# A change to a kernel

A Trainium2 kernel in Tile. Each change is traced through the code before it is run; then its result is given, and at the end why.

## The inputs

The reference program's inputs, by name, type and shape:

~~~text
L0_attn_x: float32 [4, 512, 256]
L0_attn_Wq_down: float32 [256, 48]
L0_attn_q_norm_w: float32 [48]
L0_attn_Wq_up: float32 [48, 2048]
L0_attn_Wq_rope: float32 [256, 1024]
L0_attn_Wkv_down: float32 [256, 64]
L0_attn_kv_norm_w: float32 [64]
L0_attn_Wk_up: float32 [64, 2048]
L0_attn_Wv_up: float32 [64, 2048]
L0_attn_Wk_rope: float32 [256, 1024]
L0_attn_Wout: float32 [2048, 256]
L0_ffn_gate_w: float32 [16, 256]
L0_ffn_W1: float32 [16, 176, 256]
L0_ffn_W2: float32 [16, 256, 176]
L0_ffn_W3: float32 [16, 176, 256]
L0_ffn_Ws1: float32 [352, 256]
L0_ffn_Ws2: float32 [256, 352]
L0_ffn_Ws3: float32 [352, 256]
L0_c: float32 [4, 256]
L0_wmod: float32 [256, 1536]
~~~

## The kernel

This version passes the check below. Parts that the changes do not touch are left out, as marked.

~~~python
from collections import deque
from contextlib import ExitStack
import numpy as np
import concourse.bass as bass
import concourse.tile as tile
from concourse import mybir
from concourse.bass import ts
from concourse.masks import make_identity
from concourse._compat import with_exitstack
F32 = mybir.dt.float32
I32 = mybir.dt.int32
AF = mybir.ActivationFunctionType
# ... lines 13 to 15 left out
DRAM = bass.MemoryType.DRAM
P = 128
B, S, D = 4, 512, 256
NT = S // P
KD = D // P
H, HD, RD = 16, 128, 64
NPAIR = H // 2
DQ, DKV = 48, 64
E, I = 16, 176
NG, TOPG, TOPK = 4, 2, 4
SH = 2 * I
NB = B * NT
T = B * S
# ... lines 29 to 31 left out
CAP = T + P
XS = E * CAP + P
NTILE = (T * TOPK + E * (P - 1)) // P
EARLY = -((E * (P - 1) - (T - S) * TOPK) // P)
ROW = D + 2
# ... lines 37 to 46 left out
def adaln_block(ctx: ExitStack, tc: tile.TileContext, a: dict):
    nc = tc.nc
    const = ctx.enter_context(tc.tile_pool(name="const", bufs=1))
    ident = const.tile([P, P], F32, name="ident")
    make_identity(nc, ident)
    x = const.tile([P, B * NT, D], F32, name="x")
    gw = const.tile([P, KD, E], F32, name="gw")
    before = const.tile([P, E, E], F32, name="before")
    tri = const.tile([P, P], F32, name="tri")
    ones = const.tile([P, P], F32, name="ones")
    kth = const.tile([P, TOPK, E], F32, name="kth")
    first = const.tile([P, E], F32, name="first")
    number = const.tile([P, 1], F32, name="number")
    dest = const.tile([P, NB, TOPK], I32, name="dest")
    modT = const.tile([P, 4, B], F32, name="modT")
# ... lines 62 to 64 left out
    dram = ctx.enter_context(tc.tile_pool(name="dram", bufs=1, space=DRAM))
    xs = dram.tile([XS, ROW], F32, name="xs")
    ys = dram.tile([T * TOPK, D], F32, name="ys")
    modd = dram.tile([B, 4, D], F32, name="modd")
    h2d = dram.tile([B, P, KD, S], F32, name="h2d")
    tabs = [dram.tile([n, 2], I32, name=f"tab{i}") for i, n in enumerate((EARLY, NTILE - EARLY))]
    used = dram.tile([1, E], I32, name="used")
    rdd = dram.tile([B * NPAIR, 2 * NT, P], F32, name="rdd")
    fill = const.tile([P, ROW], F32, name="fill")
    taken = const.tile([P, E], F32, name="taken")
    psum = ctx.enter_context(tc.tile_pool(name="psum", bufs=2, space=PSUM))
    one = ctx.enter_context(tc.tile_pool(name="one", bufs=1))
    mw0 = ctx.enter_context(tc.tile_pool(name="mw0", bufs=MW[0]))
    x_dram = a["x"].rearrange("b (t p) d -> p (b t) d", p=P)
    out_dram = a["out"].rearrange("b (t p) d -> p (b t) d", p=P)
    def rsqrt(out, var, n):
        nc.gpsimd.tensor_tensor(out, var, half[:, 0:n], ALU.pow)
    def norm(pool, b, name, tag, out):
        st = pool.tile([P, NT, 6], F32, tag="st", name=f"st_{name}")
        mv = pool.tile([P, NT, 2], F32, tag="mv", name=f"mv_{name}")
# ... lines 85 to 91 stand in the diff
        rs = pool.tile([P, NT], F32, tag="rs", name=f"rs_{name}")
        rsqrt(rs, ve, NT)
        nb = pool.tile([P, NT], F32, tag="nb", name=f"nb_{name}")
        xn = pool.tile([P, NT, D], F32, tag=tag, name=f"xn_{name}")
        out.append(xn)
        yield
        nc.vector.scalar_tensor_tensor(nb, mv[:, :, 0], -1.0, rs, ALU.mult, ALU.mult)
        for t in range(NT):
            nc.scalar.activation(
                xn[:, t, :], x[:, b * NT + t, :], AF.Identity, bias=nb[:, t : t + 1], scale=rs[:, t : t + 1]
# ... lines 102 to 105 left out
    rows = {}
    def spread(b):
        rows[b] = one.tile([P, 3, D], F32, tag="rows", name=f"rows_{b}")
        nc.sync.dma_start(rows[b], modd[b : b + 1, 0:3, :].to_broadcast([P, 3, D]))
    def rank(name, s, n, out):
        r = one.tile([P, NT, n], F32, tag="rk", name=f"rk_{name}")
        out.append(r)
        for t in range(0, NT, 2):
            shape = [P, 2, n, n]
            sj = s[:, t : t + 2].unsqueeze(2).to_broadcast(shape)
            si = s[:, t : t + 2].unsqueeze(3).to_broadcast(shape)
# ... lines 117 to 132 stand in the diff
            nc.vector.tensor_reduce(r[:, t : t + 2], gr, AX.X, ALU.add)
            yield
    def route(b):
        xn = []
        yield from norm(one, b, f"f{b}", "xn", xn)
        xn = xn[0]
        h2T = one.tile([P, KD, S], F32, tag="h2T", name=f"h2T_{b}")
        engine = nc.gpsimd if b < B - 1 else nc.vector
        for t in range(NT):
            engine.tensor_tensor(xn[:, t, :], xn[:, t, :], rows[b][:, 2, :], ALU.mult)
            engine.tensor_tensor(xn[:, t, :], xn[:, t, :], rows[b][:, 1, :], ALU.add)
            if b == B - 1 or t % 2:
                yield
        for k in range(KD):
            pt = psum.tile([P, S], F32, tag="st", bufs=4, name=f"pf_{b}_{k}")
            for t in range(NT):
                nc.tensor.transpose(pt[:, ts(t, P)], xn[:, t, ts(k, P)], ident)
            yield
            nc.scalar.copy(h2T[:, k, :], pt)
        nc.sync.dma_start(h2d[b], h2T)
        yield
        pg = psum.tile([P, NT, E], F32, tag="st", bufs=4, name=f"pgate_{b}")
        for t in range(NT):
            for k in range(KD):
                nc.tensor.matmul(
                    pg[:, t, :], h2T[:, k, ts(t, P)], gw[:, k, :],
                    start=(k == 0), stop=(k == KD - 1),
                )
        yield
        s = one.tile([P, NT, E], F32, tag="s", name=f"s_{b}")
        if b < B - 1:
            nc.scalar.activation(s, pg, AF.Exp, scale=-1.0)
            nc.vector.tensor_scalar(s, s, 1.0, None, ALU.add)
            nc.vector.reciprocal(s, s)
        else:
            nc.scalar.activation(s, pg, AF.Sigmoid)
        yield
        gs = one.tile([P, NT, NG], F32, tag="gs", name=f"gs_{b}")
        nc.vector.tensor_reduce(gs, s.rearrange("p t (g e) -> p t g e", g=NG), AX.X, ALU.max)
        gm = []
        yield from rank(f"g{b}", gs, NG, gm)
        gm = gm[0]
        nc.vector.tensor_scalar(gm, gm, float(TOPG), None, ALU.is_lt)
        ms = one.tile([P, NT, E], F32, tag="ms", name=f"ms_{b}")
        nc.vector.tensor_tensor(
            ms.rearrange("p t (g e) -> p t g e", g=NG),
            s.rearrange("p t (g e) -> p t g e", g=NG),
            gm.unsqueeze(3).to_broadcast([P, NT, NG, E // NG]), ALU.mult,
# ... lines 181 to 183 left out
        r = r[0]
        sel = one.tile([P, NT, E], F32, tag="sel", name=f"sel_{b}")
        nc.vector.tensor_scalar(sel, r, float(TOPK), None, ALU.is_lt)
        upto = one.tile([P, NT + 1, E], F32, tag="upto", name=f"upto_{b}")
        nc.vector.tensor_copy(upto[:, 0, :], run)
        for t in range(NT):
            nc.vector.tensor_tensor(upto[:, t + 1, :], upto[:, t, :], sel[:, t, :], ALU.add)
# ... lines 191 to 199 stand in the diff
        nc.tensor.matmul(pp, ones, upto[:, 0:NT, :], start=False, stop=True)
        yield
        sv = one.tile([P, NT, 2, E], F32, tag="sv", name=f"sv_{b}")
        nc.vector.tensor_tensor(
            sv[:, :, 0, :], pp, first.unsqueeze(1).to_broadcast([P, NT, E]), ALU.add
        )
        nc.vector.tensor_tensor(sel, sel, s, ALU.mult)
        tot = one.tile([P, NT], F32, tag="tot", name=f"tot_{b}")
        nc.vector.tensor_reduce(tot, sel, AX.X, ALU.add)
        rt = one.tile([P, NT], F32, tag="rt", name=f"rt_{b}")
        nc.vector.reciprocal(rt, tot)
        nc.vector.tensor_tensor(
            sv[:, :, 1, :], sel, rt.unsqueeze(2).to_broadcast([P, NT, E]), ALU.mult
        )
        yield
        shape = [P, NT, TOPK, E]
        eq = one.tile(shape, F32, tag="eq", name=f"eqk_{b}")
        nc.vector.tensor_tensor(
# ... lines 218 to 224 stand in the diff
            nc.vector.tensor_tensor(
                m, eq, sv[:, :, i, :].unsqueeze(2).to_broadcast(shape), ALU.mult
            )
            nc.vector.tensor_reduce(sw[:, i], m, AX.X, ALU.add)
# ... lines 229 to 255 stand in the diff
    def schedule(late):
        n_tiles = NTILE - EARLY if late else EARLY
        pn = psum.tile([P, E], F32, tag="st", bufs=4, name=f"pn_{late}")
        nc.tensor.matmul(pn, ones, run, start=True, stop=True)
        yield
        def small(name, w, dt=F32):
            return one.tile([P, w], dt, tag=f"sch_{name}", name=f"{name}_{late}")
        v = nc.vector
        ni = small("ni", E, I32)
        if late:
            ui = small("ui", E, I32)
            v.tensor_tensor(ui, pn, first, ALU.add)
            nc.sync.dma_start(used, ui[0:1, :])
        v.tensor_scalar(ni, pn, float(P - 1) if late else 0.0, None, ALU.add)
# ... lines 270 to 272 left out
        if late:
            v.tensor_tensor(n, n, taken, ALU.subtract)
        m = one.tile([P, E, E], F32, tag="gr", name=f"m_{late}")
        v.tensor_tensor(m, before, n.unsqueeze(1).to_broadcast([P, E, E]), ALU.mult)
        yield
        starts = small("starts", E)
        v.tensor_reduce(starts, m, AX.X, ALU.add)
        ends = small("ends", E)
        v.tensor_tensor(ends, starts, n, ALU.add)
# ... lines 282 to 285 left out
        v.tensor_reduce(er[:, 0:1], done[:, 1:], AX.X, ALU.add)
# ... lines 287 to 289 left out
        if late:
            v.tensor_tensor(starts, starts, taken, ALU.subtract)
        else:
            v.tensor_scalar(taken, starts, -1.0, float(EARLY), ALU.mult, ALU.add)
            v.tensor_scalar(taken, taken, 0.0, None, ALU.max)
            v.tensor_tensor(taken, taken, n, ALU.min)
        v.tensor_tensor(its, its, starts, ALU.mult)
        past = small("past", 1)
        v.tensor_reduce(past, its, AX.X, ALU.add)
        yield
        v.tensor_tensor(past, number, past, ALU.subtract)
        v.tensor_scalar(past, past, float(P), None, ALU.mult)
        v.scalar_tensor_tensor(er[:, 1:2], er[:, 0:1], float(CAP), past, ALU.mult, ALU.add)
        v.tensor_scalar(er[:, 1:2], er[:, 1:2], float(E * CAP), None, ALU.min)
        v.tensor_scalar(er[:, 0:1], er[:, 0:1], float(E - 1), None, ALU.min)
        ei = small("ei", 2, I32)
        v.tensor_copy(ei, er)
        nc.sync.dma_start(tabs[late], ei[0:n_tiles, :])
    def pad(g):
        _, v = nc.values_load_multi_w_load_instructions(
            used[:, ts(g, NT)], engines=[mybir.EngineType.SP], min_val=0, max_val=E * CAP,
            skip_runtime_bounds_check_because="at most T tokens choose an expert",
        )
        for i, r in enumerate(v):
# ... lines 314 to 326 stand in the diff
        big = actx.enter_context(tc.tile_pool(name="big", bufs=2))
        tmp = actx.enter_context(tc.tile_pool(name="tmp", bufs=2))
        wdown = aw.tile([P, KD, DKV + DQ], F32, name="wdown")
        wqr = aw.tile([P, KD, H * RD], F32, name="wqr")
        wkr = aw.tile([P, KD, H * RD], F32, name="wkr")
        rope = aw.tile([P, 2, S], F32, name="rope")
        wqk = aw.tile([P, NPAIR, P], F32, name="wqk")
        cq = aw.tile([P, NT, P], F32, name="cq")
        wvo = aw.tile([P, NPAIR, D], F32, name="wvo")
        qn = aw.tile([DQ, 1], F32, name="qn")
        kvn = aw.tile([P, 1], F32, name="kvn")
        cT = aw.tile([P, KD, B], F32, name="cT")
        sc = aw.tile([P, KD, B], F32, name="sc")
        kb = [aw.tile([P, 2, S], F32, name=f"kb{i}") for i in range(2)]
        ckT = aw.tile([P, S], F32, name="ckT")
        wm = a["wmod"].rearrange("(k p) n -> p k n", p=P)
        room = tmp.tile([P, 4, KD, 2 * D], F32, tag="et", name="room", bufs=1)
# ... lines 344 to 350 stand in the diff
        nc.sync.dma_start(wmod[0], wm[:, :, 0 : 2 * D])
        nc.sync.dma_start(wdown, a["wdown"].rearrange("(k p) n -> p k n", p=P))
        nc.sync.dma_start(kvn, a["kvn"])
        nc.sync.dma_start(qn, a["qn"])
        nc.sync.dma_start(wqr, a["wqr"].rearrange("(k p) n -> p k n", p=P))
        nc.sync.dma_start(wq, a["wqT"].rearrange("(h p) r -> p h r", p=P))
# ... lines 357 to 363 stand in the diff
        nc.gpsimd.memset(cq, 0.0)
        def rest():
            for i in range(2):
                nc.sync.dma_start(wmod[1 + i], wm[:, :, (2 + 2 * i) * D : (4 + 2 * i) * D])
            for b in range(1, B):
                nc.sync.dma_start(x[:, ts(b, NT), :], x_dram[:, ts(b, NT), :])
            nc.sync.dma_start(gw, a["gw"].rearrange("(k p) n -> p k n", p=P))
            for t, n in ((before, "before"), (tri, "tri"), (ones, "ones"), (kth, "kth"), (first, "first"), (number, "number"), (dest, "dest")):
                nc.sync.dma_start(t, a[n])
        def modulate():
            nc.scalar.activation(sc, cT, AF.Silu)
            pm = psum.tile([P, 4, B], F32, tag="st", bufs=4, name="pm")
            for m in range(4):
                for k in range(KD):
                    nc.tensor.matmul(
                        pm[:, m, :], wmod[0][:, k, ts(m, P)], sc[:, k, :],
# ... lines 380 to 382 left out
            nc.vector.tensor_scalar(modT[:, 2:4, :], modT[:, 2:4, :], 1.0, None, ALU.add)
        def absorb():
            for g in range(2):
                pq = psum.tile([DQ, NPAIR, DKV], F32, tag="st", bufs=4, name=f"pwqk_{g}")
                for i in range(NPAIR):
                    nc.tensor.matmul(
                        pq[:, i, :], wq[:, g * NPAIR + i, :], wk[:, g * NPAIR + i, :],
                        start=True, stop=True,
                    )
                nc.vector.tensor_scalar(
                    wqk[0:DQ, ts(g, NPAIR // 2), :].rearrange("p j (i r) -> p (j i) r", i=2),
                    pq, qn, SCALE, ALU.mult, ALU.mult,
                )
        def gates():
            for g in range(NPAIR // 2):
                pv = psum.tile([P, 2, D], F32, tag="st", bufs=4, name=f"pwvo_{g}")
                for i in range(2):
# ... lines 400 to 406 stand in the diff
            mod = one.tile([B, 4, D], F32, tag="h2T", name="mod")
            for i in range(2):
                pg = psum.tile([B, 2, D], F32, tag="st", bufs=4, name=f"pg_{i}")
                for k in range(KD):
                    nc.tensor.matmul(
                        pg.rearrange("b i d -> b (i d)"), sc[:, k, :], wmod[1 + i][:, k, :],
                        start=(k == 0), stop=(k == KD - 1),
# ... lines 414 to 416 left out
            nc.vector.tensor_scalar(mod[:, 2], mod[:, 2], 1.0, None, ALU.add)
            for i in (0, 3):
                yield
                g = mod[:, i]
                sign = tmp.tile([B, D], F32, tag="sign", name=f"sign_{i}", bufs=1)
                nc.vector.tensor_scalar(sign, g, 0.0, 2.0, ALU.is_ge, ALU.mult)
                nc.vector.tensor_scalar(sign, sign, -1.0, None, ALU.add)
                nc.vector.tensor_tensor(g, g, sign, ALU.mult)
                nc.vector.scalar_tensor_tensor(g, g, 0.25, sign, ALU.max, ALU.mult)
            nc.sync.dma_start(modd, mod)
            nc.sync.dma_start(fill, a["fill"])
            nc.sync.dma_start(xs[E * CAP : XS, :], fill)
        st = {}
        def down(b):
            hT = big.tile([P, KD, S], F32, tag="hT", name=f"hT_{b}")
            d = st[b] = dict(hT=hT, qb={}, ctxT={})
            xn = []
            yield from norm(one, b, f"a{b}", "xn", xn)
            xn = xn[0]
            for k in range(KD):
                pt = psum.tile([P, S], F32, tag="st", bufs=4, name=f"pt_{b}_{k}")
                for t in range(NT):
                    nc.tensor.transpose(pt[:, ts(t, P)], xn[:, t, ts(k, P)], ident)
# ... lines 440 to 444 left out
            pd = psum.tile([P, NT, DKV + DQ], F32, tag="st", bufs=4, name=f"pd_{b}")
            for t in range(NT):
                for k in range(KD):
                    nc.tensor.matmul(
                        pd[:, t, :], hT[:, k, ts(t, P)], wdown[:, k, :],
                        start=(k == 0), stop=(k == KD - 1),
                    )
            yield
            cr = one.tile([P, NT, DKV + DQ], F32, tag="cr", name=f"cr_{b}")
            nc.scalar.copy(cr, pd)
            sq = one.tile([P, NT, DKV + DQ], F32, tag="sq", name=f"sq_{b}")
            nc.vector.tensor_tensor(sq, cr, cr, ALU.mult)
            yield
            ss = one.tile([P, 2, NT], F32, tag="ss", name=f"ss_{b}")
            nc.vector.tensor_reduce(ss[:, 0, :], sq[:, :, 0:DKV], AX.X, ALU.add)
            nc.vector.tensor_reduce(ss[:, 1, :], sq[:, :, DKV:], AX.X, ALU.add)
            nc.vector.tensor_scalar(ss[:, 0, :], ss[:, 0, :], 1.0 / DKV, RMS_EPS, ALU.mult, ALU.add)
            nc.vector.tensor_scalar(ss[:, 1, :], ss[:, 1, :], 1.0 / DQ, RMS_EPS, ALU.mult, ALU.add)
            rr = one.tile([P, 2, NT], F32, tag="rr", name=f"rr_{b}")
            rsqrt(rr.rearrange("p c t -> p (c t)"), ss.rearrange("p c t -> p (c t)"), 2 * NT)
            yield
            ckv = d["ckv"] = big.tile([P, NT, 2, DKV], F32, tag="ckv", name=f"ckv_{b}")
            rk = rr[:, 0, :].unsqueeze(2).to_broadcast([P, NT, DKV])
            for i in range(2):
                nc.vector.tensor_tensor(ckv[:, :, i, :], cr[:, :, 0:DKV], rk, ALU.mult)
            yield
            pk = psum.tile([P, S], F32, tag="st", bufs=4, name=f"pk_{b}")
            for t in range(NT):
                nc.tensor.transpose(pk[:, ts(t, P)], ckv[:, t].rearrange("p i r -> p (i r)"), ident)
            nc.vector.tensor_tensor(
                cq[:, :, 0:DQ], cr[:, :, DKV:], rr[:, 1, :].unsqueeze(2).to_broadcast([P, NT, DQ]), ALU.mult
            )
            yield
            pc = psum.tile([P, S], F32, tag="st", bufs=4, name=f"pc_{b}")
            for t in range(NT):
                nc.tensor.transpose(pc[:, ts(t, P)], cq[:, t, :], ident)
            nc.scalar.activation(ckT, pk, AF.Copy, scale=kvn)
            yield
            cqT = d["cqT"] = big.tile([P, S], F32, tag="cqT", name=f"cqT_{b}")
            nc.scalar.copy(cqT, pc)
        def keys(i):
            for s in range(2):
                r = slice(s * 64, s * 64 + 64)
                nc.gpsimd.tensor_copy(kb[i][r, s, :], ckT[r, :])
        def turned(b, j, which):
            d = st[b]
            if which == "q":
                d["qb"][j] = big.tile([P, 2, S], F32, tag="qb", name=f"qb_{b}_{j}")
            w, dst = (wqr, d["qb"][j]) if which == "q" else (wkr, kb[j % 2])
            pp = psum.tile([P, S], F32, tag="proj", name=f"pp{which}_{b}_{j}")
            for k in range(KD):
# ... lines 496 to 522 stand in the diff
            nc.tensor.matmul(
                pc, st[b]["qb"][j][:, s, ts(t, P)], kb[j % 2][:, s, :], start=True, stop=True
            )
            return pc
        def soft(g, slot, pc):
            nm = tmp.tile([P, 1], F32, tag="nm", name=f"nm_{g}_{slot}", bufs=4)
            nc.vector.tensor_reduce(nm, pc, AX.X, ALU.max, negate=True)
            if slot == 0:
                den[g] = tmp.tile([P, 2 * NT], F32, tag="den", name=f"den_{g}", bufs=2)
                at[g] = tmp.tile([P, NT, 2, NT, NT, 32], F32, tag="a", name=f"a_{g}")
            if g < LASTP:
                e = tmp.tile([P, S], F32, tag="e", name=f"e_{g}_{slot}", bufs=4)
            else:
                e = at[g].rearrange("p l s h t j -> p (l s h t j)")[:, ts(slot, S)]
            nc.scalar.activation(e, pc, AF.Exp, bias=nm, accum_out=den[g][:, slot : slot + 1])
            es[g, slot] = e
            def after():
                s, t = divmod(slot, NT)
                if g == LASTP:
                    rd = tmp.tile([P, 1], F32, tag="rd1", name=f"rd_{g}_{slot}", bufs=4)
                    nc.vector.reciprocal(rd, den[g][:, slot : slot + 1])
                    nc.vector.tensor_scalar(e, e, rd, None, ALU.mult)
                    return
                nc.vector.transpose(
                    at[g][:, :, s, :, t, :].rearrange("p l h j -> p h l j"),
                    e.rearrange("p (h l j) -> p h l j", l=NT, j=32),
                )
                if slot == 2 * NT - 1:
                    move(g)
            return after
        def move(g):
            rd = tmp.tile([P, 2 * NT], F32, tag="rd", name=f"rd_{g}", bufs=2)
            nc.vector.reciprocal(rd, den[g])
            rds[g] = rd
            et[g] = tmp.tile([P, NT, 2, NT, P], F32, tag="et", name=f"et_{g}", bufs=1)
            for q in range(NT):
                for l in range(NT):
                    nc.sync.dma_start(
                        et[g][ts(l, 32), q].rearrange("p s h n -> p (s h n)"),
                        at[g][ts(q, 32), l].rearrange("p s h t j -> p (s h t j)"),
                    )
        def everywhere(g):
            pr = psum.tile([2 * NT, P], F32, tag="st", bufs=4, name=f"prd_{g}")
            nc.tensor.transpose(pr, rds[g], ident)
            rdT = tmp.tile([2 * NT, P], F32, tag="rdT", name=f"rdT_{g}", bufs=1)
            rdb[g] = tmp.tile([P, S], F32, tag="rdb", name=f"rdb_{g}", bufs=1)
            def after():
                nc.scalar.copy(rdT, pr)
                nc.sync.dma_start(rdd[g], rdT)
                for s in range(2):
                    nc.sync.dma_start(
                        rdb[g][ts(s, 64), :],
                        rdd[g, ts(s, NT), :].rearrange("t p -> (t p)").unsqueeze(0).to_broadcast([64, S]),
                    )
            return after
        def flip(g, s, k, vector):
            pt = psum.tile([P, S], F32, tag="st", bufs=4, name=f"ptr_{g}_{s}_{k}")
            for t in range(NT):
                nc.tensor.transpose(pt[:, ts(t, P)], es[g, s * NT + t][:, ts(k, P)], ident)
            if (s, k) == (0, 0):
                et[g] = tmp.tile([P, NT, 2, NT, P], F32, tag="et", name=f"et_{g}", bufs=1)
# ... lines 584 to 587 left out
            else:
                nc.scalar.copy(out, pt)
        def values(g):
            b, j = pairs[g]
            d = st[b]
            cx = psum.tile([P, S], F32, tag="proj", name=f"cx_{g}")
# ... lines 594 to 600 left out
            def after():
                ctxT = d["ctxT"][j] = big.tile([P, S], F32, tag="ctxT", name=f"ctxT_{g}")
                out = ctxT.rearrange("p (t q j) -> p q t j", q=NT, j=32)
                v = cx.rearrange("p (q t j) -> p q t j", q=NT, j=32)
                if g == LASTP:
                    nc.vector.tensor_copy(out, v)
                else:
                    nc.vector.tensor_tensor(
# ... lines 609 to 618 stand in the diff
                ]
                for po in d["po"]:
                    nc.tensor.matmul(
# ... lines 622 to 651 stand in the diff
                step(kind)
        first_down = down(0)
        for _ in range(5):
            next(first_down)
        modulate()
        nc.gpsimd.tensor_scalar(wqr, wqr, SCALE, None, ALU.mult)
        for _ in range(4):
            next(first_down)
        turned(0, 0, "q")()
        absorb()
        turned_k = turned(0, 0, "k")
        for _ in first_down:
# ... lines 664 to 670 stand in the diff
        LASTP = len(pairs) - 1
        den, at, es, et, rds, rdb = {}, {}, {}, {}, {}, {}
        then_do = []
        ahead = None
# ... lines 675 to 712 stand in the diff
            f()
        values(LASTP - 1)()
        step_all("route")
# ... lines 716 to 727 stand in the diff
        at = i - EARLY * late
        n = min(AHEAD, (NTILE - EARLY if late else EARLY) - at)
        _, v = nc.values_load_multi_w_load_instructions(
            tabs[late][at : at + n, :].rearrange("i c -> (i c)").unsqueeze(0),
            engines=[mybir.EngineType.SP], min_val=0, max_val=E * CAP,
            skip_runtime_bounds_check_because="both are clamped where they are computed",
        )
        for k in range(n):
            e = nc.s_assert_within(
                v[2 * k], 0, E - 1, skip_runtime_bounds_check_because="clamped where it is computed"
            )
            found[i + k] = e, v[2 * k + 1]
    def load(i):
        late = int(i >= EARLY)
# ... lines 742 to 746 left out
        nc.sync.dma_start(we, a["we"][bass.ds(e, 1)].rearrange("o p n -> p (o n)"))
        wl = pool.tile([I2, 2 * D], F32, tag="wl", name=f"wl_{i}")
        nc.sync.dma_start(wl, a["wl"][bass.ds(e, 1)].rearrange("o p n -> p (o n)"))
        xt = pool.tile([P, ROW], F32, tag="xt", name=f"xt_{i}")
        d = nc.sync.dma_start(xt, xs[bass.ds(r, P), :])
        if not late:
            tc.declare_no_dep(d.ins, group="late", reason="the last batch's rows come behind these")
            tc.add_to_no_dep_group("early", d.ins)
        return xt, we, wl
    def turn(xt, i):
        px = psum.tile([P, KD, P], F32, tag="st", bufs=4, name=f"px_{i}")
        for k in range(KD):
            nc.tensor.transpose(px[:, k, :], xt[:, ts(k, P)], ident)
# ... lines 760 to 762 left out
    def hidden(i, xT, we):
# ... lines 764 to 771 left out
        nc.vector.tensor_tensor(g, g, ph[:, I:], ALU.mult)
        return g
    def back(i, g):
        pg = psum.tile([I2, 2, P], F32, tag="st", bufs=4, name=f"pgT_{i}")
        for f in range(2):
            nc.tensor.transpose(pg[:, f, :], g[:, ts(f, I2)], ident)
        gT = mt.tile([I2, 2, P], F32, tag="gT", name=f"gT_{i}")
        nc.scalar.copy(gT, pg)
        return gT
    def output(i, gT, xt, we, wl):
        py = psum.tile([P, D], F32, tag=f"po{i % 2}", bufs=1, name=f"py_{i}")
        for f in range(2):
            nc.tensor.matmul(py, gT[:, f, :], wl[:, ts(f, D)], start=(f == 0), stop=(f == 1))
        y = mt.tile([P, D], F32, tag="y", name=f"y_{i}", bufs=12)
        nc.scalar.activation(y, py, AF.Copy, scale=xt[:, D : D + 1])
        s = nc.gpsimd.indirect_dma_start(
            out=ys[:, :],
            out_offset=bass.IndirectOffsetOnAxis(ap=xt[:, D + 1 : D + 2].bitcast(I32), axis=0),
            in_=y, in_offset=None, bounds_check=T * TOPK - 1, oob_is_err=False,
        )
        tc.declare_no_dep(s.ins, group="out", reason="each row is written once")
        tc.add_to_no_dep_group("out", s.ins)
    loaded, turned, g = {}, {}, {}
    ws13 = mt.tile([P, KD, 2 * SH], F32, name="ws13", bufs=1)
    ws2 = mt.tile([P, NFS, D], F32, name="ws2", bufs=1)
    gb = mt.tile([P, B, D], F32, name="gb", bufs=1)
    h2T = []
    late_rows = [mt.tile([P, TOPK, ROW], F32, tag=f"h{t}", name=f"hl_{t}", bufs=1) for t in range(NT)]
    last = route(B - 1)
    for i in range(-2, NTILE):
        if i + 2 < NTILE:
            loaded[i + 2] = load(i + 2)
            turned[i + 2] = turn(loaded[i + 2][0], i + 2)
        if i >= 0:
            gT = back(i, g.pop(i))
        if 0 <= i + 1 < NTILE:
            g[i + 1] = hidden(i + 1, turned.pop(i + 1), loaded[i + 1][1])
        if i >= 0:
            output(i, gT, *loaded.pop(i))
# ... lines 811 to 816 stand in the diff
                ws2[:, 0 : NFS - 1, :], a["ws2"][0 : (NFS - 1) * P, :].rearrange("(f p) d -> p f d", p=P)
            )
            nc.sync.dma_start(ws2[0:LASTS, NFS - 1, :], a["ws2"][(NFS - 1) * P : SH, :])
            nc.sync.dma_start(gb, modd[:, 3, :].unsqueeze(0).to_broadcast([P, B, D]))
            for b in range(B):
                h2T.append(mt.tile([P, KD, S], F32, tag=f"h{b}", name=f"h2_{b}", bufs=1))
                nc.sync.dma_start(h2T[b], h2d[b])
    order.close()
    def combine(t):
        yt = mt.tile([P, TOPK, D], F32, tag="yt", name=f"yt_{t}", bufs=4)
        nc.sync.dma_start(
            yt, ys[t * P * TOPK : (t + 1) * P * TOPK, :].rearrange("(p k) d -> p k d", k=TOPK)
        )
        nc.vector.tensor_tensor(yt[:, 0:2, :], yt[:, 0:2, :], yt[:, 2:4, :], ALU.add)
        nc.gpsimd.tensor_tensor(yt[:, 0, :], yt[:, 0, :], yt[:, 1, :], ALU.add)
        nc.vector.tensor_tensor(yt[:, 0, :], yt[:, 0, :], gb[:, t // NT, :], ALU.mult)
        nc.gpsimd.tensor_tensor(x[:, t, :], x[:, t, :], yt[:, 0, :], ALU.add)
    def shared(b):
        gs = []
        for f in range(NFS):
            m = P if f < NFS - 1 else LASTS
            p = [psum.tile([P, S], F32, tag=("st", "proj")[i], bufs=(4, 2)[i], name=f"ps{i}_{b}_{f}") for i in range(2)]
# ... lines 839 to 844 left out
            g = mt.tile([P, S], F32, tag="sg", name=f"sg_{b}_{f}", bufs=6)
            nc.scalar.activation(g[0:m, :], p[0][0:m, :], AF.Silu)
            nc.vector.tensor_tensor(g[0:m, :], g[0:m, :], p[1][0:m, :], ALU.mult)
            gs.append(g)
        for t in range(NT):
            pz = psum.tile([P, D], F32, tag="st", bufs=4, name=f"pz_{b}_{t}")
            for f in range(NFS):
                m = P if f < NFS - 1 else LASTS
                nc.tensor.matmul(
                    pz, gs[f][0:m, ts(t, P)], ws2[0:m, f, :], start=(f == 0), stop=(f == NFS - 1)
                )
            z = mt.tile([P, D], F32, tag="z", name=f"z_{b}_{t}", bufs=4)
            nc.vector.tensor_tensor(z, pz, gb[:, b, :], ALU.mult)
            nc.vector.tensor_tensor(z, z, x[:, b * NT + t, :], ALU.add)
            nc.sync.dma_start(out_dram[:, b * NT + t, :], z)
    for b in range(B):
# ... lines 861 to 863 left out
def _rope_tables():
    f32 = np.float32
    freqs = f32(1.0) / f32(THETA) ** (np.arange(0, RD, 2, dtype=f32) / f32(RD))
    ang = np.outer(np.arange(S, dtype=f32), freqs.astype(f32)).astype(f32).astype(np.float64)
    cos = np.repeat(np.cos(ang).T, 2, axis=0)
    sin = np.repeat(np.sin(ang).T, 2, axis=0)
    sin[1::2] *= -1.0
    both = np.stack([np.tile(cos, (2, 1)), np.tile(sin, (2, 1))], axis=1)
    return np.ascontiguousarray(both.astype(f32))
def kernel(**inputs):
# ... lines 874 to 876 left out
    def swap_pairs(w):
        return w.reshape(D, NPAIR, 2, RD)[:, :, ::-1].reshape(D, H * RD)
    w13 = np.concatenate([v["L0_ffn_W1"], v["L0_ffn_W3"]], axis=1).transpose(0, 2, 1)
    w2 = v["L0_ffn_W2"].transpose(0, 2, 1)
    fill = np.zeros((P, ROW), np.float32)
    fill[:, D + 1] = np.full(P, NOWHERE, np.int32).view(np.float32)
    token = np.arange(T, dtype=np.int32).reshape(NB, P).T
# ... lines 884 to 924 left out
~~~

## The check

Each version is built for the chip and then run in the instruction-level simulator with its race detector on. The run must end, and the outputs must be finite and agree with the reference within bounds. A version can fail by a data race, a semaphore race, a deadlock, NaN or inf, wrong values, a read of memory that it has not written, or a refusal by the build. The simulator fills memory that was never written with NaN and refuses most reads of bytes that still belong to an earlier tile. Tile gives a tile its slot at its first write; tiles of one tag take their slots in the order in which the code first writes them, while other ready work may be reordered; a deadlock over slots is found when the kernel is built. The race detector takes semaphore waits and drains, with what follows from them, as order. Queue order serves between TensorE's matmuls and transposes, except in the row-tile case below; on another engine it does not order a compute instruction's write after an earlier compute instruction's read, whatever the distance. It also counts as data races, when nothing orders them, two engines on one PSUM bank and 32-partition quadrant, reads included; two matmuls from different row tiles of one tiling mode into one bank and quadrant; and two Pool instructions in which different Q7 cores both read or both write the same 16 partitions, the cores being counted from each operand's start partition. A wait on an engine's compute instruction covers its earlier compute instructions. Most reads of SBUF or PSUM bytes last written under another tensor's name are refused, padding included.

## Change 1, to the kernel above

~~~diff
--- before.py
+++ after.py
@@ -85,7 +85,7 @@
         for t in range(NT):
             nc.vector.bn_stats(st[:, t, :], x[:, b * NT + t, :])
             nc.vector.bn_aggr(mv[:, t, :], st[:, t, :])
-            if t % 2:
+            if t == 1:
                 yield
         ve = pool.tile([P, NT], F32, tag="ve", name=f"ve_{name}")
         nc.vector.tensor_scalar(ve, mv[:, :, 1], LN_EPS, None, ALU.add)
@@ -117,16 +117,12 @@
             gr = one.tile(shape, F32, tag="gr", name=f"gr_{name}_{t}")
             eq = one.tile(shape, F32, tag="eq", name=f"eq_{name}_{t}")
             nc.vector.tensor_tensor(gr, sj, si, ALU.is_gt)
-            if n > NG:
-                yield
             nc.vector.tensor_tensor(eq, sj, si, ALU.is_equal)
             if n > NG:
                 yield
             nc.vector.tensor_tensor(
                 eq, eq, before[:, 0:n, 0:n].unsqueeze(1).to_broadcast(shape), ALU.mult
             )
-            if n > NG:
-                yield
             nc.vector.tensor_tensor(gr, gr, eq, ALU.add)
             if n > NG:
                 yield
@@ -191,9 +187,6 @@
         nc.vector.tensor_copy(run, upto[:, NT, :])
         if b == B - 1:
             yield from schedule(1)
-            for g in range(E // NT):
-                yield
-                pad(g)
         yield
         pp = psum.tile([P, NT, E], F32, tag="st", bufs=4, name=f"ppos_{b}")
         nc.tensor.matmul(pp, tri, sel, start=True, stop=False)
@@ -218,7 +211,6 @@
             eq, r.unsqueeze(2).to_broadcast(shape), kth.unsqueeze(1).to_broadcast(shape),
             ALU.is_equal,
         )
-        yield
         sw = one.tile([P, 2, NT, TOPK], F32, tag="sw", name=f"sw_{b}")
         for i in range(2):
             m = one.tile(shape, F32, tag="gr", name=f"mk_{b}_{i}")
@@ -229,27 +221,29 @@
             yield
         si = one.tile([P, NT, TOPK], I32, tag="si", name=f"si_{b}", bufs=2)
         nc.vector.tensor_copy(si, sw[:, 0])
+        yield
         for t in range(NT):
-            if b < B - 1:
-                h = one.tile([P, TOPK, ROW], F32, tag="hr", name=f"hr_{b}_{t}")
-            else:
-                h = late_rows[t]
-            nc.scalar.copy(h[:, :, 0:D], xn[:, t, :].unsqueeze(1).to_broadcast([P, TOPK, D]))
-            nc.vector.tensor_copy(h[:, :, D], sw[:, 1, t, :])
-            nc.vector.tensor_copy(h[:, :, D + 1].bitcast(I32), dest[:, b * NT + t, :])
-            for k in range(TOPK):
-                i = nc.gpsimd.indirect_dma_start(
-                    out=xs[:, :],
-                    out_offset=bass.IndirectOffsetOnAxis(ap=si[:, t, k : k + 1], axis=0),
-                    in_=h[:, k, :], in_offset=None, bounds_check=XS - 1, oob_is_err=False,
-                )
-                tc.declare_no_dep(i.ins, group="scatter", reason="each row is written once")
-                tc.add_to_no_dep_group("scatter", i.ins)
-                tc.declare_no_dep(i.ins, group="pad", reason="those rows are no token's")
-                if b == B - 1:
-                    tc.add_to_no_dep_group("late", i.ins)
-            yield
-            if b < B - 1:
+            for k2 in range(0, TOPK, 2):
+                if b < B - 1:
+                    h = one.tile([P, 2, ROW], F32, tag="hr", name=f"hr_{b}_{t}_{k2}", bufs=2)
+                else:
+                    h = late_rows[t][:, k2 : k2 + 2, :]
+                nc.scalar.copy(h[:, :, 0:D], xn[:, t, :].unsqueeze(1).to_broadcast([P, 2, D]))
+                nc.vector.tensor_copy(h[:, :, D], sw[:, 1, t, k2 : k2 + 2])
+                nc.vector.tensor_copy(h[:, :, D + 1].bitcast(I32), dest[:, b * NT + t, k2 : k2 + 2])
+                yield "scatter"
+                for k in range(2):
+                    n = (b * NT + t) * TOPK + k2 + k
+                    track = (n % E * CAP + (1 + n // E) * P) * ROW
+                    to = xs[0:P, :]
+                    to = bass.AP(to.tensor, to.offset, to.ap, dep_tracking_offset=track)
+                    i = nc.gpsimd.indirect_dma_start(
+                        out=to,
+                        out_offset=bass.IndirectOffsetOnAxis(ap=si[:, t, k2 + k : k2 + k + 1], axis=0),
+                        in_=h[:, k, :], in_offset=None, bounds_check=XS - 1, oob_is_err=False,
+                    )
+                    if b == B - 1:
+                        tc.add_to_no_dep_group("late", i.ins)
                 yield
         if b == B - 2:
             yield from schedule(0)
@@ -314,13 +308,11 @@
             to = xs[bass.ds(r, P - 1), :]
             to = bass.AP(to.tensor, to.offset, to.ap, dep_tracking_offset=(NT * g + i) * CAP * ROW)
             d = nc.sync.dma_start(to, fill[0 : P - 1, :])
-            tc.declare_no_dep(d.ins, group="scatter", reason="these rows are no token's")
             tc.declare_no_dep(d.ins, group="early", reason="early tiles hold tokens alone")
-            tc.add_to_no_dep_group("pad", d.ins)
             tc.add_to_no_dep_group("late", d.ins)
     order = ExitStack()
     order.enter_context(
-        tc.manual_schedule(engines={getattr(mybir.EngineType, e) for e in ("PE", "DVE", "Activation", "SP")})
+        tc.manual_schedule(engines={getattr(mybir.EngineType, e) for e in ("PE", "DVE", "Activation", "Pool", "SP")})
     )
     with ExitStack() as actx:
         aw = actx.enter_context(tc.tile_pool(name="aw", bufs=1))
@@ -344,7 +336,7 @@
         wmod = [room[:, i] for i in range(3)]
         wk = room[:, 3].rearrange("p k n -> p (k n)").rearrange("p (h r) -> p h r", r=DKV)
         wq = one.tile([P, H, DQ], F32, tag="h2T", name="wq")
-        wv = one.tile([P, H, DKV], F32, tag="hr", name="wv")
+        wv = [one.tile([P, H // 2, DKV], F32, tag="hr", name=f"wv{i}", bufs=2) for i in range(2)]
         wo = tmp.tile([P, H, D], F32, tag="a", name="wo")
         nc.sync.dma_start(cT, a["cT"].rearrange("(k p) b -> p k b", p=P))
         nc.sync.dma_start(x[:, 0:NT, :], x_dram[:, 0:NT, :])
@@ -357,7 +349,9 @@
         nc.sync.dma_start(wk, a["wkT"].rearrange("(h p) r -> p h r", p=P))
         nc.sync.dma_start(rope, a["rope"])
         nc.sync.dma_start(wkr, a["wkr"].rearrange("(k p) n -> p k n", p=P))
-        nc.sync.dma_start(wv, a["wvT"].rearrange("(h p) r -> p h r", p=P))
+        wvT = a["wvT"].rearrange("(h p) r -> p h r", p=P)
+        for i in range(2):
+            nc.sync.dma_start(wv[i], wvT[:, ts(i, H // 2), :])
         nc.sync.dma_start(wo, a["wo"].rearrange("(h p) d -> p h d", p=P))
         nc.vector.memset(run, 0.0)
         nc.gpsimd.memset(wqk, 0.0)
@@ -400,7 +394,7 @@
                     for s in range(2):
                         h = 4 * g + 2 * i + s
                         nc.tensor.matmul(
-                            pv[s * 64 : (s + 1) * 64, i, :], wv[:, h, :], wo[:, h, :], start=True, stop=True,
+                            pv[s * 64 : (s + 1) * 64, i, :], wv[h // NPAIR][:, h % NPAIR, :], wo[:, h, :], start=True, stop=True,
                         )
                 yield
                 nc.vector.tensor_scalar(wvo[:, ts(g, 2), :], pv, kvn, None, ALU.mult)
@@ -496,27 +490,25 @@
                 nc.tensor.matmul(
                     pp, w[:, k, ts(j, P)], d["hT"][:, k, :], start=(k == 0), stop=(k == KD - 1)
                 )
+            t0 = tmp.tile([P, S], F32, tag="t0", name=f"t0{which}_{b}_{j}", bufs=1)
+            nc.scalar.copy(t0, pp)
             def after():
-                t0 = tmp.tile([P, S], F32, tag="t0", name=f"t0{which}_{b}_{j}", bufs=1)
-                nc.scalar.copy(t0, pp)
                 t1 = tmp.tile([P, S], F32, tag="t1", name=f"t1{which}_{b}_{j}", bufs=1)
                 nc.gpsimd.tensor_tensor(t1, t0, rope[:, 0, :], ALU.mult)
                 t2 = tmp.tile([P, S], F32, tag="t2", name=f"t2{which}_{b}_{j}", bufs=1)
                 nc.vector.tensor_tensor(t2, pp, rope[:, 1, :], ALU.mult)
-                t3 = tmp.tile([P, S], F32, tag="t3", name=f"t3{which}_{b}_{j}", bufs=1)
+                t3 = tmp.tile([P, S], F32, tag="t3", name=f"t3{which}_{b}_{j}")
                 nc.vector.stream_shuffle(t3, t2, SWAP)
+                nc.gpsimd.tensor_tensor(dst[64:128, 0, :], t1[64:128, :], t3[64:128, :], ALU.add)
                 nc.gpsimd.tensor_tensor(dst[0:64, 1, :], t1[0:64, :], t3[0:64, :], ALU.add)
-                nc.gpsimd.tensor_tensor(dst[64:128, 0, :], t1[64:128, :], t3[64:128, :], ALU.add)
             return after
         def absorbed(b, j):
             d = st[b]
             qb = d["qb"][j]
             pa = psum.tile([P, S], F32, tag="proj", name=f"pa_{b}_{j}")
             nc.tensor.matmul(pa, wqk[:, j, :], d["cqT"], start=True, stop=True)
-            def after():
-                nc.scalar.copy(qb[0:64, 0, :], pa[0:64, :])
-                nc.scalar.copy(qb[64:128, 1, :], pa[64:128, :])
-            return after
+            nc.scalar.copy(qb[0:64, 0, :], pa[0:64, :])
+            nc.scalar.copy(qb[64:128, 1, :], pa[64:128, :])
         def score(b, j, slot):
             s, t = divmod(slot, NT)
             pc = psum.tile([P, S], F32, tag="st", bufs=4, name=f"psc_{b}_{j}_{slot}")
@@ -609,10 +601,10 @@
                         out, v, rdb[g].rearrange("p (t q j) -> p q t j", q=NT, j=32), ALU.mult
                     )
             return after
-        def project(g, ts2):
+        def project(g, t):
             b, j = pairs[g]
             d = st[b]
-            if j == 0 and 0 in ts2:
+            if (j, t) == (0, 0):
                 d["po"] = [
                     psum.tile([P, 2, D], F32, tag=f"po{t2}", bufs=1, name=f"po_{b}_{t2}")
                     for t2 in range(NT // 2)
@@ -622,30 +614,30 @@
                         po.rearrange("p t d -> p (t d)"), wqk[64:65, 0, :],
                         wqk[64:65, 0:NT, :].rearrange("p j r -> p (j r)"), start=True, stop=False,
                     )
-            for t2 in ts2:
-                for t in (2 * t2, 2 * t2 + 1):
-                    nc.tensor.matmul(
-                        d["po"][t2][:, t % 2, :], d["ctxT"][j][:, ts(t, P)], wvo[:, j, :],
-                        start=False, stop=(j == NPAIR - 1 and t % 2 == 1),
-                    )
-            def after():
-                for t2 in ts2:
-                    if j == NPAIR - 1:
-                        o = one.tile([P, 2, D], F32, tag=("o", "sq")[t2], name=f"o_{b}_{t2}")
-                        nc.vector.tensor_tensor(
-                            o, d["po"][t2], rows[b][:, 0, :].unsqueeze(1).to_broadcast([P, 2, D]), ALU.mult
-                        )
-                        xs = x[:, b * NT + 2 * t2 : b * NT + 2 * t2 + 2, :]
-                        nc.gpsimd.tensor_tensor(xs, xs, o, ALU.add)
-            return after
+            t2 = t // 2
+            nc.tensor.matmul(
+                d["po"][t2][:, t % 2, :], d["ctxT"][j][:, ts(t, P)], wvo[:, j, :],
+                start=False, stop=(j == NPAIR - 1 and t % 2 == 1),
+            )
+            if j == NPAIR - 1 and t % 2:
+                o = one.tile([P, 2, D], F32, tag=("gr", "eq")[t2], name=f"o_{b}_{t2}")
+                nc.vector.tensor_tensor(
+                    o, d["po"][t2], rows[b][:, 0, :].unsqueeze(1).to_broadcast([P, 2, D]), ALU.mult
+                )
+                xb = x[:, b * NT + 2 * t2 : b * NT + 2 * t2 + 2, :]
+                nc.gpsimd.tensor_tensor(xb, xb, o, ALU.add)
         steps = {"down": deque(), "route": deque()}
-        def step(kind):
+        held = {}
+        def step(kind, free=True):
             q = steps[kind]
             while q:
+                if held.get(kind) and not free:
+                    return
                 try:
-                    next(q[0])
+                    held[kind] = next(q[0])
                     return
                 except StopIteration:
+                    held[kind] = None
                     q.popleft()
         def step_all(kind):
             while steps[kind]:
@@ -664,7 +656,7 @@
             pass
         turned_k()
         keys(0)
-        absorbed(0, 0)()
+        absorbed(0, 0)
         rest()
         steps["route"].append(gates())
         pairs = [(b, j) for b in range(B) for j in range(NPAIR)]
@@ -675,38 +667,42 @@
         for g, (b, j) in enumerate(pairs):
             then = pairs[g + 1] if g < LASTP else None
             for slot in range(2 * NT):
-                if (j, slot) == (0, 0) and b + 1 < B:
+                if (j, slot) == (2 if b == 0 else 0, 0) and b + 1 < B:
                     steps["down"].append(down(b + 1))
-                if (j, slot) == (2, 0) and b:
+                if (j, slot) == (2, 1) and b:
                     steps["route"].append(route(b - 1))
                 if (j, slot) == (6, 0):
                     spread(b)
                 todo, then_do = then_do, []
                 pc = ahead or score(b, j, slot)
                 ahead = None
-                then_do.append(soft(g, slot, pc))
+                turn = soft(g, slot, pc)
                 for f in todo:
                     f()
+                then_do.append(turn)
                 if slot == 0 and g > 1:
                     ahead = score(b, j, 1)
                     then_do.append(values(g - 2))
-                if slot == 0 and g > 0:
-                    then_do.append(everywhere(g - 1))
-                if slot == 1 and j == 0:
-                    keys(1)
-                if slot == 1 and j == NPAIR - 1 and then:
-                    keys(0)
-                if slot in (5, 6) and g > 1:
-                    then_do.append(project(g - 2, (slot - 5,)))
+                if slot == 1:
+                    if g:
+                        then_do.append(everywhere(g - 1))
+                    if j == 0:
+                        keys(1)
+                    if j == NPAIR - 1 and then:
+                        keys(0)
                 if then is not None:
+                    if slot == 1:
+                        then_do.insert(0, turned(*then, "k"))
                     if slot == 2:
-                        then_do.append(turned(*then, "q"))
+                        then_do.insert(0, turned(*then, "q"))
                     if slot == 3:
-                        then_do.append(turned(*then, "k"))
-                    if slot == 4:
-                        then_do.append(absorbed(*then))
-                for _ in range(2 if g == 0 else 1):
-                    step("down" if steps["down"] and (g or slot > 3) else "route")
+                        absorbed(*then)
+                if slot >= NT and g > 1:
+                    project(g - 2, slot - NT)
+                if steps["down"]:
+                    step("down")
+                else:
+                    step("route", slot not in (1, 2, 3))
             if j == NPAIR - 2:
                 step_all("down")
         for f in then_do:
@@ -716,12 +712,16 @@
         for k in range(NT):
             for s in range(2):
                 flip(LASTP, s, k, s == 1)
-            if k == 1:
-                project(LASTP - 1, (0, 1))()
+            project(LASTP - 1, k)
         values(LASTP)()
-        project(LASTP, (0, 1))()
+        for t in range(NT):
+            project(LASTP, t)
     mw = ctx.enter_context(tc.tile_pool(name="mw", bufs=MW[1]))
     mt = ctx.enter_context(tc.tile_pool(name="mt", bufs=2))
+    order.close()
+    order.enter_context(
+        tc.manual_schedule(engines={getattr(mybir.EngineType, e) for e in ("PE", "DVE", "Activation", "SP")})
+    )
     found = {}
     def look_up(i):
         late = int(i >= EARLY)
@@ -811,6 +811,8 @@
         if i >= 0:
             for _ in range(ROUTE_STEPS):
                 next(last, None)
+        if EARLY - 8 <= i < EARLY - 8 + E // NT:
+            pad(i - EARLY + 8)
         if i == EARLY + sum(MW):
             nc.sync.dma_start(ws13, a["ws13"].rearrange("(k p) n -> p k n", p=P))
             nc.sync.dma_start(
~~~

### Trace

1. The hunks, in order.
- `norm`: `if t == 1` drops the yield at t=3.
- `rank`: two yields removed.
- `route`: `pad(g)` removed; one yield moved behind `si`.
- Scatter: `h` is `[P, 2, ROW]`, tag `hr`, bufs=2; `yield "scatter"`; `out` becomes `xs[0:P, :]` with a `dep_tracking_offset`; groups "scatter" and "pad" go.
- `manual_schedule` gains Pool for the attention part and is reopened without it afterwards.
- `wv` split into two `hr` tiles.
- `turned`: `t0` copied at once; `t3` takes bufs=2; the two Pool adds swap.
- `absorbed`: copies at once.
- `project`: one `t` per call; `o` uses tags `gr`, `eq`.
- `step` holds a "scatter" yield; main loop reordered; `down(1)` starts at j=2; `route` at slot 1.
- Tail: `project` per `t`.
- MoE loop: `pad` at trips EARLY-8 to EARLY-5.

2. Constants. T=2048, CAP=2176, XS=34944, NTILE=(8192+2032)//128=79. EARLY=-((2032-6144)//128)=33. `pad(0..3)` is therefore traced at i=25..28, after `load(27)` to `load(30)`, all early tiles.

3. Prologue count. `norm` now yields four times instead of five, so five `next(first_down)` reach one yield further before `modulate()`. In `route` the same pattern is transposes, yield, copy. If `down` follows it, the yields are: 1 to 4 in `norm`, 5 after the k=0 transposes, 6 after the k=0 copy and k=1 transposes. The evacuation into `hT` and its yields stand in lines 440 to 444, which are left out. The comparable `modT` is written by `modulate()`, and whether the evacuation reading it now comes before that call depends on those lines. In the old count five nexts covered the five `norm` yields; now they cover four and one more. With one yield per k, the old code would not yet have copied k=0 before `modulate()`. The question cannot be settled from the printed lines and is a real risk of a read before a write.

4. Proj tag, bufs=2. Order in one pair: slot 0 `cx`(g-2), slot 1 `pp`k, slot 2 `pp`q, slot 3 `pa`. `cx` is read by its `after` in the slot 1 todo, before `pp`q needs its slot. `pp`k is read in the slot 2 todo, before `pa` at slot 3. `pp`q is read at slot 3 and `pa` at once. Every release is traced before the allocation that needs it.

5. `t0`, bufs=1. Slot 1 writes `t0`k; the slot 2 todo runs `after`, whose Pool multiply reads it; only then `turned(*then, "q")` writes `t0`q. In the prologue `turned(0,0,"q")()` completes before the k call. `t1` and `t2` are written and read inside one `after`. No cycle.

6. `kb` and `keys`. `turned(then,"k")` writes `kb[(j+1)%2]` at slot 2 of pair g, while scores of g read `kb[j%2]`. Written regions: `[64:128,0]` and `[0:64,1]` by `turned`, the other two by `keys`. `keys(0)` at j=7 needs `ckT` of b+1; `step_all("down")` at j=6 supplies it, also for b=0. `keys(1)` at j=0 reads `ckT` at slot 1; `down(b+1)` overwrites it about ten yields later. The Pool adds start at matching partitions for all operands.

7. `qb`. Allocated at slot 2, `turned` part written at slot 3 todo, `absorbed` part at slot 3; first read by `score` of g+1. With bufs=2 the slot belonged to pair g-1, finished. Complete before use.

8. `project(g-2, slot-4)`. `ctxT[j]` is set at slot 1. For j=0, t=0 the zeroing matmul has `start=True` over each whole `po` bank; later ones accumulate, `stop` at j=7 odd t. `po0` is read on VectorE after t=1 while t=2, 3 write `po1`, another bank. For batch b the final adds into `x` are traced at pair (b+1,1), slots 5 and 7, and `route(b)` starts at (b+1,2), so `norm` reads the updated rows.

9. Tags `gr`, `eq` for `o`, bufs=1. A hazard arises if `route` holds `eq` across a yield while `o` takes it: under the fixed VectorE order that would be a slot deadlock. `o` is written at (b+1,1). `route(b-1)` runs from (b,2) to (b,7), except what `down` takes. For b≥1 `down` starts at j=0 and uses about 15 steps, so `route` gets about 47 steps, less holds. Its yields: 4+2+2+1+1+1 (11), group rank 2, rank 6, then about 6, scatters 16, about 40, plus `schedule(0)` for b=2. Each "scatter" landing in slots 1 to 3 stalls up to three steps. Any leftover is in the scatter phase, where `eq` and `gr` are free, or in `schedule`, where `m` (tag `gr`) is held over a yield. For `route(2)`, `schedule(0)` falls in batch 3, and the next `o` comes in the tail after `step_all("route")`. `gates` holds neither tag. Closed.

10. Tag `xn`, bufs=1. `route(b-1)` reads `xn` up to its last scatter copy; `down(b+2)` writes a new `xn` at its third step, (b+1,0) slot 2, on ScalarE. If `route` has copies left, they come later on the same queue and the slot never frees. Scatter steps: per pair of 8 slots, a held scatter at slot 1 loses up to three steps, so about five or six steps per pair. Steps before the scatters number about 24, ending near (b,5) slot 1. The 16 scatter steps then need about three pairs at five to six each: 15 to 18 available through (b,7). The last `xn` read comes at scatter step 15. The margin is thin but appears to hold; `spread(b)` at j=6 needs `rows[b-1]`, which `route` finished with early.

11. `hr`, bufs=2. `wv[0]`, `wv[1]` fill both slots; `h // 8`, `h % 8` cover heads 0..15. `gates` releases them in batch 0, before any `h`. Two slots of 2080 bytes replace one of 4128. The tag grows by 32 bytes.

12. Scatter destination. `out` is now `xs[0:P]` while `bounds_check=XS - 1` is 34943 and indices reach far past row 127. The Trainium skill does not say whether the builder ties `bounds_check` to the destination's first dimension. A refusal or an out-of-bounds report here is plausible. Tracking ranges: row n%16·2176 + (1+n//16)·128, n up to 255, last ending at 17·128 = CAP; all are disjoint from each other and from the pad ranges, rows 0..126 of each expert.

13. Ordering on `xs`. `load` reads at a register offset; late loads must follow all scatters and pads, early loads skip group "late". Pad rows start at `used[e]`, past every token row, so pad and scatter touch different bytes.

14. `pad` and `used`. `used` is written in `schedule(1)` inside `route(3)`, about 22 steps in. It must be traced before i=25; `ROUTE_STEPS` is left out. With one step per trip, 26 steps precede `pad(0)`, which suffices narrowly.

15. Forecast. No printed line forces a failure. Ranked risks: the narrowed `xs[0:P, :]` destination with the full bounds check (build refusal), the shifted prologue count (unwritten `modT`), the thin `xn` margin (deadlock). The riskiest access is the indirect scatter, kept apart from its neighbours by disjoint `track` ranges and bounded by `bounds_check=XS - 1`. A pass is forecast with moderate confidence.

Verdict before the run: it passes the check (chance of passing: 54 in 100).

### Result

The version read memory that it had not written, or went out of bounds.

~~~text
IndexError: indirect indices [2176, 2178, 2179, 2180, 2181, 2186, 2187, 2190, 2197, 2200, 2201, 4352, 4354, 4355, 4358, 6531, 6533, 6537, 6539, 6543, 6544, 6547, 6556, 6559, 6560, 8706, 8711, 8716, 8717, 8720, 10881, 10890, 10892, 10894, 10899, 10900, 10903, 10904, 10905, 10908, 10909, 10915, 13057, 13061, 13066, 13067, 13069, 15233, 15243, 15244, 15252, 17409, 17414, 17432, 17433, 17438, 19584, 19589, 19591, 19595, 19600, 19604, 19609, 19610, 19613, 19616, 19618, 19619, 21762, 21765, 21766, 21767, 21768, 21774, 21778, 21785, 23938, 23943, 23959, 23963, 26116, 26117, 26118, 26130, 26137, 26143, 28290, 28292, 28300, 28304, 28306, 28310, 28311, 28323, 30466, 30468, 30469, 30473, 30477, 30478, 30479, 30481, 30482, 30487, 30488, 30489, 32646, 32654, 32661, 32662, 32667, 32668, 32670, 32676, 32679, 32682, 32683, 32688, 32689, 32692] address outside the 33024-element indirect tensor and the bo
~~~

## Trying a fix

Step 12 found it: 33024 is P * ROW, the extent of `xs[0:P, :]`, and index 2176, which is CAP, lies beyond its 128 rows. The message is cut. The scatter needs `xs[:, :]` again; its group declarations and those in `pad` must then replace the narrow tracking ranges.

~~~diff
--- before.py
+++ after.py
@@ -234,13 +234,12 @@
                 yield "scatter"
                 for k in range(2):
-                    n = (b * NT + t) * TOPK + k2 + k
-                    track = (n % E * CAP + (1 + n // E) * P) * ROW
-                    to = xs[0:P, :]
-                    to = bass.AP(to.tensor, to.offset, to.ap, dep_tracking_offset=track)
                     i = nc.gpsimd.indirect_dma_start(
-                        out=to,
+                        out=xs[:, :],
                         out_offset=bass.IndirectOffsetOnAxis(ap=si[:, t, k2 + k : k2 + k + 1], axis=0),
                         in_=h[:, k, :], in_offset=None, bounds_check=XS - 1, oob_is_err=False,
                     )
+                    tc.declare_no_dep(i.ins, group="scatter", reason="each row is written once")
+                    tc.add_to_no_dep_group("scatter", i.ins)
+                    tc.declare_no_dep(i.ins, group="pad", reason="those rows are no token's")
                     if b == B - 1:
                         tc.add_to_no_dep_group("late", i.ins)
@@ -309,5 +308,7 @@
             to = bass.AP(to.tensor, to.offset, to.ap, dep_tracking_offset=(NT * g + i) * CAP * ROW)
             d = nc.sync.dma_start(to, fill[0 : P - 1, :])
+            tc.declare_no_dep(d.ins, group="scatter", reason="these rows are no token's")
             tc.declare_no_dep(d.ins, group="early", reason="early tiles hold tokens alone")
+            tc.add_to_no_dep_group("pad", d.ins)
             tc.add_to_no_dep_group("late", d.ins)
     order = ExitStack()
~~~

All XS rows lie inside the destination again, so every index below the bounds check is legal. The groups are those of the passing kernel, and their claims still hold, since token rows are unique and the pad rows begin behind them. The new risk is what the first stop hid: the moved `pad` calls, the last batch's scatters that must be traced before the first late load, and races in the reordered attention loop. The build already succeeded, so a slot deadlock is unlikely. Chance of passing: 77 in 100.

The patched version passed the check.

The run confirms that the whole `xs` as destination cures the fault; the patched version was not run on a chip. "must then replace" is too strong: without the declarations, Tile would order overlapping accesses, so they spare waits. No run tested the `pad` hunk alone. The patch gives up the tracking ranges that stood in for the groups. The printed scatter into `ys` already passes `ys[:, :]`.

## Why change 1 failed

The deciding rule comes from the message: an index that `bounds_check` admits must address inside the access pattern given as `out`, and `dep_tracking_offset=track` did not widen it. Before the change `out=xs[:, :]` protected the lines, its 34944 rows matching `bounds_check=XS - 1`. The addressed rows lie inside the allocation of `xs`, so a chip would likely write the intended bytes, but this is not run.

The trace in hindsight. Step 12 reached the lines: "`out` is now `xs[0:P]` while `bounds_check=XS - 1` is 34943 and indices reach far past row 127." It called an out-of-bounds report "plausible" and moved to the tracking ranges without closing the question.

Step 15 then ranked it as a "build refusal" and closed it as "bounded by `bounds_check=XS - 1`". That is false: the bound admits 34944 rows against a view of 128. The indices are run-time data in `si`, and any token routed to expert 1 or above exceeds the view on every schedule. That pointed to an out-of-bounds access in the run, so the opening of step 15, "No printed line forces a failure", was false too.

The counts in step 2 recount correctly. Step 12 miscounts: `n = (b * NT + t) * TOPK + k2 + k` ends at 15 × 4 + 3 = 63, not 255, so the last tracked range ends at row 5 × 128 = 640 of its expert, not at CAP. The ranges are disjoint all the same. The patched version keeps the prologue count of step 3 and the shared `xn` tag of step 10 and passed, so neither risk came about in the check.

To carry over. When a change narrows the `out` view of an indirect DMA, compare the largest index and `bounds_check` with the row count of that view. Here a bound larger than the view let indices address outside it, and `dep_tracking_offset` did not extend it.
